# A change to a kernel

A Trainium2 kernel in raw Bass for eight cores. Each change is traced through the code before it is run; then its result is given, and at the end why.

## The inputs

From the reference program:

~~~python
kernel_name = 'mk_sandwich_d1_jaxref_2048_acc702'
def setup_inputs(seed: int = 0):
    np.random.seed(seed)
    _w = jnp.asarray
    def _L0_attn_setup():
        import jax, jax.numpy as jnp
        import numpy as np
        B, L, C, K = (4, 1024, 32, 64)
        key = jax.random.key(seed)
        k1, k2, k3, k4, k5 = jax.random.split(key, 5)
        scale = 1.0 / np.sqrt(K)
        return {'x': jax.random.normal(k1, (B, L, C * K), dtype=jnp.float32), 'Wqkv': jax.random.normal(k2, (C, K, 3 * K), dtype=jnp.float32) * scale, 'bqkv': jax.random.normal(k3, (C, 3 * K), dtype=jnp.float32) * 0.02, 'Wout': jax.random.normal(k4, (K, K), dtype=jnp.float32) * scale, 'bout': jax.random.normal(k5, (K,), dtype=jnp.float32) * 0.02}
    _L0_attn_in = _L0_attn_setup()
    def _L0_ffn_setup():
        import jax, jax.numpy as jnp
        import numpy as np
        DIM_IN = 2048
        DIM_HIDDEN = 8192
        key = jax.random.key(seed)
        k_x, k_g, k_u, k_d = jax.random.split(key, 4)
        s_in = 1.0 / np.sqrt(DIM_IN)
        s_hid = 1.0 / np.sqrt(DIM_HIDDEN)
        x = jax.random.normal(k_x, (4, 2048, DIM_IN), dtype=jnp.float32)
        w_gate = jax.random.uniform(k_g, (DIM_HIDDEN, DIM_IN), jnp.float32, -s_in, s_in)
        w_up = jax.random.uniform(k_u, (DIM_HIDDEN, DIM_IN), jnp.float32, -s_in, s_in)
        w_down = jax.random.uniform(k_d, (DIM_IN, DIM_HIDDEN), jnp.float32, -s_hid, s_hid)
        return {'x': x, 'w_gate': w_gate, 'w_up': w_up, 'w_down': w_down}
    _L0_ffn_in = _L0_ffn_setup()
    _d = {
        "L0_attn_x": _L0_attn_in["x"],
        "L0_attn_Wqkv": _L0_attn_in["Wqkv"],
        "L0_attn_bqkv": _L0_attn_in["bqkv"],
        "L0_attn_Wout": _L0_attn_in["Wout"],
        "L0_attn_bout": _L0_attn_in["bout"],
        "L0_ffn_w_gate": _L0_ffn_in["w_gate"],
        "L0_ffn_w_up": _L0_ffn_in["w_up"],
        "L0_ffn_w_down": _L0_ffn_in["w_down"],
    }
    _x0 = _d["L0_attn_x"]
    _d["L0_attn_x"] = jax.random.normal(jax.random.fold_in(jax.random.key(seed), 1), (4, 4096, 2048), dtype=_x0.dtype)
    del _x0
    return _d
~~~

## The kernel

This version passes the check below. Parts that the changes do not touch are left out, as marked.

~~~python
import numpy as np
import concourse.bass as bass
import concourse.mybir as mybir
from concourse.bass_utils import run_bass_kernel_spmd
F32 = mybir.dt.float32
BF16 = mybir.dt.bfloat16
AF = mybir.ActivationFunctionType
ALU = mybir.AluOpType
NCORES = 8
D = 2048
HID = 8192
TOK = 2048
T = 128
NC = TOK // T
W = 512
NW = TOK // W
# ... lines 17 to 23 stand in the diff
NR = 4
NCAST = 8
def atoms(g):
    s = g - FFN0
    if s < 0 or s >= 64 * NW:
        return []
    w, r = divmod(s, 64)
    return [(w, a) for a in range(3 * r // 2, 3 * (r + 1) // 2)]
def piece(a):
    if a < 32:
        return "gu", 0, a
    if a < 48:
        return "down", 0, a - 32
    if a < 80:
        return "gu", 1, a - 16
    return "down", 1, a - 80
def build_program():
    nc = bass.Bass("TRN2", target_bir_lowering=False)
    xH = nc.dram_tensor("xH", [TOK, D], F32, kind="ExternalInput").ap()
# ... lines 43 to 52 left out
    x2h = nc.dram_tensor("x2h", [TOK, D], BF16, kind="Internal").ap()
    xnh = nc.dram_tensor("xnh", [TOK, D], BF16, kind="Internal").ap()
    yT = nc.dram_tensor("yT", [D, TOK], F32, kind="ExternalOutput").ap()
    yv = yT.rearrange("(fp p) tok -> p fp tok", p=128)
    A_ = nc.alloc_sbuf_tensor
# ... lines 58 to 68 left out
    xb_sb = [A_(f"xb_sb{i}", [128, NFT * T], BF16) for i in range(NX)]
    sq_sb = A_("sq_sb", [128, NFT * T], BF16)
    xn1_sb = A_("xn1_sb", [128, NFT * T], BF16)
    es_sb = A_("es_sb", [128, NE * 4096], BF16)
    q_sb = [A_(f"q_sb{i}", [128, 16 * T], BF16) for i in range(2)]
    k_sb = [A_(f"k_sb{i}", [128, 32 * T], BF16) for i in range(2)]
    v_sb = [A_(f"v_sb{i}", [128, 16 * T], BF16) for i in range(2)]
# ... lines 76 to 79 left out
    ao_sb = A_("ao_sb", [128, NFT * T], BF16)
    a_sb = {n: A_(f"a_sb{n}", [128, T], BF16) for n in (1, 2, 3)}
    b_sb = {n: A_(f"b_sb{n}", [128, T], BF16) for n in (1, 2, 3)}
    mean_sb = A_("mean_sb", [128, T], F32)
    msq_sb = A_("msq_sb", [128, T], F32)
    var_sb = A_("var_sb", [128, T], F32)
    xn2_sb = A_("xn2_sb", [128, 4 * NFT * T], BF16)
    gated_sb = A_("gated_sb", [128, 32 * W], BF16)
    y2_sb = A_("y2_sb", [128, NFT * W], BF16)
    e1_sb = A_("e1_sb", [128, W], F32)
    m_sb = [A_(f"m_sb{i}", [128, W], BF16) for i in range(2)]
    sqw_sb = [A_(f"sqw_sb{i}", [128, W], BF16) for i in range(2)]
    x2s_sb = [A_(f"x2s_sb{i}", [128, W], BF16) for i in range(2)]
    outs_sb = A_("outs_sb", [128, W], F32)
    a4_sb = A_("a4_sb", [128, W], BF16)
    b4_sb = A_("b4_sb", [128, W], BF16)
    mean4_sb = A_("mean4_sb", [128, W], F32)
    P_ = nc.alloc_psum_tensor
    fps = [P_(f"fps{i}", [128, 512], F32) for i in range(4)]
    acc = [P_(f"acc{i}", [128, 512], F32) for i in range(2)]
    mps = [P_(f"mps{i}", [128, 512], F32) for i in range(2)]
    xn2v = xn2_sb.ap().rearrange("p (c f t) -> p c f t", c=4, f=NFT)
    aov = ao_sb.ap().rearrange("p (f t) -> p f t", f=NFT)
    def es(n):
        return es_sb.ap()[:, (n % NE) * 4096:(n % NE + 1) * 4096]
    S_ = nc.alloc_semaphore
    d_wq, d_wout, d_bias = S_("d_wq"), S_("d_wout"), S_("d_bias")
# ... lines 107 to 115 stand in the diff
    d_end = [S_(f"d_end{i}") for i in range(8)]
    p_st = {n: S_(f"p_st{n}") for n in (1, 2, 3)}
    p_qkv, p_acc, p_tile, p_st4 = S_("p_qkv"), S_("p_acc"), S_("p_tile"), S_("p_st4")
    a_sq = {n: S_(f"a_sq{n}") for n in (1, 2, 3)}
    a_rs = {n: S_(f"a_rs{n}") for n in (1, 2, 3)}
    a_qkv, a_ao, a_exp, a_rz = S_("a_qkv"), S_("a_ao"), S_("a_exp"), S_("a_rz")
    a_sig, a_y2, a_sq4, a_rs4 = S_("a_sig"), S_("a_y2"), S_("a_sq4"), S_("a_rs4")
    v_init = S_("v_init")
# ... lines 124 to 132 stand in the diff
        o = 2 * 4096 + 1024 * (dt % 8)
# ... lines 134 to 143 stand in the diff
                tensor.matmul(out=mps[bank].ap()[:, 0:T], lhsT=ones_sb.ap(),
                              rhs=src.ap()[:, ft * T:(ft + 1) * T],
                              start=(ft == 0), stop=(ft == NFT - 1), skip_group_check=True)
            tensor.wait_ge(a_sq[k], c + 1)
            for ft in range(NFT):
                mm = tensor.matmul(out=mps[bank].ap()[:, T:2 * T], lhsT=ones_sb.ap(),
                                   rhs=sq_sb.ap()[:, ft * T:(ft + 1) * T],
                                   start=(ft == 0), stop=(ft == NFT - 1), skip_group_check=True)
            mm.then_inc(p_st[k], 1)
        def in_stats(c):
            tensor.wait_ge(d_x[c % NX], x_count(c))
            if c == 0:
                tensor.wait_ge(v_init, 1)
            else:
                tensor.wait_ge(a_qkv, 8 * c)
            stats(1, c, xb_sb[c % NX], 0)
        def out_stats(c):
            tensor.wait_ge(a_ao, 4 * c + 4)
# ... lines 162 to 187 stand in the diff
                        cp, r0, r1, blk = 4 * u + i, 64 * b, 64 * b + 64, 16
                    else:
                        cp, r0, r1 = 8 * (u % 2) + 4 * b + i, 0, 128
                        blk = 0 if u < 6 else 32
                    mm = tensor.matmul(
                        out=mps[b].ap()[:, i * T:(i + 1) * T],
                        lhsT=wq_sb.ap()[r0:r1, (blk + cp) * 128:(blk + cp + 1) * 128],
                        rhs=xn1_sb.ap()[r0:r1, cp * T:(cp + 1) * T],
                        start=True, stop=True)
            mm.then_inc(p_qkv, 1)
        def accumulate(n):
            half, jj = n // 8, n % 8
            tensor.wait_ge(v_p, n + 1)
            if jj == 0:
                if n == 0:
                    tensor.wait_ge(d_wout, 16)
                else:
                    tensor.wait_ge(a_ao, 2 * half)
            pv = es(n).rearrange("p (j m s t) -> p j s m t", j=2, m=16, s=2)
# ... lines 207 to 210 left out
                            out=acc[mh].ap()[64 * par:64 * par + 64, :],
                            lhsT=wout_sb.ap()[:, 64 * par:64 * par + 64],
                            rhs=pv[:, j, par, 8 * mh:8 * mh + 8, :],
                            start=(jj == 0 and j == 0), stop=(jj == 7 and j == 1),
                            tile_position=(0, 64 * par), skip_group_check=True)
            mm.then_inc(p_acc, 1)
        def stats4(w, dt):
            tensor.wait_ge(v_y2, 16 * w + dt + 1)
            tensor.matmul(out=fps[2].ap(), lhsT=ones_sb.ap(),
                          rhs=y2_sb.ap()[:, dt * W:(dt + 1) * W],
                          start=(dt == 0), stop=(dt == NFT - 1))
            tensor.wait_ge(a_sq4, 16 * w + dt + 1)
            tensor.matmul(out=fps[3].ap(), lhsT=ones_sb.ap(), rhs=sqw_sb[dt % 2].ap(),
                          start=(dt == 0), stop=(dt == NFT - 1)).then_inc(p_st4, 1)
        def gate_up(w, a, h):
            n = 64 * w + h
            fb = 2 * (h % 2)
            for i in range(2):
                t = 192 * w + 2 * a + i
# ... lines 230 to 237 stand in the diff
                    tensor.wait_ge(v_gated, n - 1)
                if h == 32:
                    tensor.wait_ge(a_y2, 16 * w + 15 + i)
                elif h == 0 and w > 0:
                    tensor.wait_ge(v_y2, 16 * (w - 1) + 15 + i)
                elif h == 1 and w > 0:
                    tensor.wait_ge(v_ln4, 4 * (w - 1) + 3)
                for ft in range(NFT):
                    mm = tensor.matmul(out=fps[fb + i].ap(),
                                       lhsT=ring_sb[t % NR].ap()[:, ft * 128:(ft + 1) * 128],
                                       rhs=xn2v[:, :, ft, :],
                                       start=(ft == 0), stop=(ft == NFT - 1))
                mm.then_inc(p_tile, 1)
        def down(w, a, hh, dt):
            for i in range(2):
                t = 192 * w + 2 * a + i
                tensor.wait_ge(d_ring[t % NR], 16 * (t // NR + 1))
                if i == 0:
                    if dt == 0:
                        tensor.wait_ge(v_gated, 64 * w + 32 * hh + 31)
                    elif dt >= 2 and hh == 0:
                        tensor.wait_ge(a_y2, 16 * w + dt - 1)
                    elif dt >= 2:
                        tensor.wait_ge(v_y2, 16 * w + dt - 1)
                for sh in range(16):
# ... lines 263 to 265 left out
                    mm = tensor.matmul(out=fps[dt % 2].ap(),
                                       lhsT=ring_sb[t % NR].ap()[:, sh * 128:(sh + 1) * 128],
                                       rhs=gated_sb.ap()[:, ht * W:(ht + 1) * W],
                                       start=(ht == 0), stop=(ht == 31))
                mm.then_inc(p_tile, 1)
# ... lines 271 to 273 left out
            kind, hh, i = piece(a)
            if kind == "gu":
                gate_up(w, a, i)
                if i == 0 and w > 0:
                    stats4(w - 1, 14)
                    stats4(w - 1, 15)
            else:
                down(w, a, hh, i)
        in_stats(0)
        for u in range(8):
            qkv(0, u)
        for g in range(NSTEP):
            c, k = divmod(g, 16)
            if 2 <= g < NOP + 2:
                accumulate(g - 2)
            at = atoms(g)
            if at:
                ffn(*at[0])
# ... lines 292 to 305 stand in the diff
        stats4(NW - 1, 14)
        stats4(NW - 1, 15)
    def dve_program(vector):
        vector.memset(ones_sb.ap(), 1.0).then_inc(v_init, 1)
        vector.memset(cst_sb.ap()[:, 0:1], EPS)
        vector.memset(cst_sb.ap()[:, 1:2], 1.0).then_inc(v_init, 1)
        def norm_math(k, c):
            sem, n0, bank = v_ln[k], 4 * c, 1 if k == 3 else 0
            vector.wait_ge(p_st[k], c + 1)
            vector.tensor_scalar_mul(out=mean_sb.ap(), in0=mps[bank].ap()[:, 0:T],
                                     scalar1=1.0 / D).then_inc(sem, 1)
            vector.wait_ge(sem, n0 + 1)
            vector.tensor_mul(out=msq_sb.ap(), in0=mean_sb.ap(), in1=mean_sb.ap()).then_inc(sem, 1)
            vector.wait_ge(sem, n0 + 2)
            vector.scalar_tensor_tensor(out=var_sb.ap(), in0=mps[bank].ap()[:, T:2 * T],
                                        scalar=1.0 / D, in1=msq_sb.ap(), op0=ALU.mult,
# ... lines 322 to 335 stand in the diff
            q = q_sb[c % 2].ap().rearrange("p (j t) -> p j t", j=16)[:, 2 * jj:2 * jj + 2, ts]
            k = k_sb[c % 2].ap().rearrange("p (e t) -> p e t", e=32)[:, :, ts]
            s = es(n).rearrange("p (j e t) -> p j e t", j=2, e=32)
            if n % 16 == 0:
                vector.wait_ge(a_qkv, 8 * c + 6)
            if n >= NE:
                vector.wait_ge(p_acc, n - NE + 1)
            vector.tensor_tensor(out=s, in0=q.unsqueeze(2).broadcast_to([128, 2, 32, 64]),
                                 in1=k.unsqueeze(1).broadcast_to([128, 2, 32, 64]),
                                 op=ALU.mult).then_inc(v_s, 1)
        def row_sums(n):
            e = es(n).rearrange("p (j x) -> p j x", j=2)
            z = zs_sb.ap().rearrange("p (j x) -> p j x", j=2)
            vector.wait_ge(a_exp, n + 1)
            vector.tensor_add(out=z, in0=e[:, :, 0:1024], in1=e[:, :, 1024:2048]).then_inc(v_z, 1)
            for i, ww in enumerate((512, 256, 128)):
                vector.wait_ge(v_z, 5 * n + 1 + i)
                vector.tensor_add(out=z[:, :, 0:ww], in0=z[:, :, 0:ww],
# ... lines 354 to 359 left out
        def weigh(n):
# ... lines 361 to 366 left out
            if n % 16 == 0:
                vector.wait_ge(a_qkv, 8 * c + 8)
# ... lines 369 to 374 left out
            vector.tensor_tensor(out=p, in0=p,
                                 in1=u.unsqueeze(2).broadcast_to([128, 2, 32, 64]),
                                 op=ALU.mult).then_inc(v_p, 1)
        def gated(w, h):
# ... lines 379 to 383 left out
            vector.wait_ge(p_tile, 192 * w + 2 * (h + 16 * (h // 32)) + 2)
            vector.wait_ge(v_t1, n + 1)
            if h == 32:
                vector.wait_ge(p_tile, 192 * w + 96)
            elif h == 0 and w > 0:
                vector.wait_ge(p_tile, 192 * w)
            vector.tensor_mul(out=gated_sb.ap()[:, hs * W:(hs + 1) * W],
                              in0=m_sb[pb].ap(), in1=fps[fb + 1].ap()).then_inc(v_gated, 1)
        def add_half(w, dt):
            y = y2_sb.ap()[:, dt * W:(dt + 1) * W]
            vector.wait_ge(p_tile, 192 * w + 160 + 2 * dt + 2)
            if dt == 0:
                vector.wait_ge(a_y2, 16 * w + 16)
            vector.tensor_add(out=y, in0=y, in1=fps[dt % 2].ap()).then_inc(v_y2, 1)
        def out_math(w):
            n0 = 4 * w
            vector.wait_ge(p_st4, 16 * w + 16)
            vector.tensor_scalar_mul(out=mean4_sb.ap(), in0=fps[2].ap(),
                                     scalar1=1.0 / D).then_inc(v_ln4, 1)
            vector.wait_ge(v_ln4, n0 + 1)
            vector.tensor_mul(out=e1_sb.ap(), in0=mean4_sb.ap(),
                              in1=mean4_sb.ap()).then_inc(v_ln4, 1)
            vector.wait_ge(v_ln4, n0 + 2)
            vector.scalar_tensor_tensor(out=e1_sb.ap(), in0=fps[3].ap(), scalar=1.0 / D,
                                        in1=e1_sb.ap(), op0=ALU.mult,
# ... lines 409 to 433 stand in the diff
                gated(w, i)
                if i == 0 and w > 0:
                    out_math(w - 1)
                elif i == 1 and w > 0:
                    out_shift(w - 1)
            elif hh == 1:
# ... lines 440 to 445 stand in the diff
            if k == 1 and c + 1 < NC:
# ... lines 447 to 454 stand in the diff
            if late:
                ffn(*late[0])
            if g < NOP:
                row_sums(g)
            if 1 <= g <= NOP:
                weigh(g - 1)
# ... lines 461 to 478 stand in the diff
            scalar.activation(out=sq_sb.ap(), in_=src.ap(), func=AF.Square).then_inc(a_sq[k], 1)
        def in_squares(c):
# ... lines 481 to 510 stand in the diff
            scalar.wait_ge(p_qkv, 8 * c + u + 1)
            if c == 0 and u == 0:
                scalar.wait_ge(d_bias, 64)
            if c >= 2:
                if u == 0:
                    scalar.wait_ge(v_s, 16 * (c - 1))
                elif u == 6:
                    scalar.wait_ge(v_u, 16 * (c - 1))
            for b in range(2):
                for i in range(4):
                    if u < 4:
                        e = 2 * (4 * u + i) + b
                        dst, bias, col = k_sb[c % 2], bk_sb, e
                    else:
                        cp = 8 * (u % 2) + 4 * b + i
                        dst, bias, col = (q_sb[c % 2], bq_sb, cp) if u < 6 else (v_sb[c % 2], bv_sb, cp)
                    op = scalar.activation(out=dst.ap()[:, col * T:(col + 1) * T],
                                           in_=mps[b].ap()[:, i * T:(i + 1) * T],
                                           func=AF.Identity, bias=bias.ap()[:, col:col + 1])
            op.then_inc(a_qkv, 1)
# ... lines 531 to 537 stand in the diff
                    in_=acc[mh].ap().rearrange("p (m t) -> p m t", m=8), func=AF.Identity,
                    bias=bo_sb.ap()[:, 0:1]).then_inc(a_ao, 1)
        def exps(n):
            scalar.wait_ge(v_s, n + 1)
            scalar.activation(out=es(n), in_=es(n), func=AF.Exp, scale=0.125).then_inc(a_exp, 1)
        def inv_z(n):
            scalar.wait_ge(v_z, 5 * n + 5)
            if n >= 2:
                scalar.wait_ge(v_u, n - 1)
            scalar.activation(out=rz_sb[n % 2].ap(), in_=zf_sb[n % 2].ap(),
                              func=AF.Ln).then_inc(a_rz, 1)
            scalar.wait_ge(a_rz, 2 * n + 1)
            scalar.activation(out=rz_sb[n % 2].ap(), in_=rz_sb[n % 2].ap(), func=AF.Exp,
                              scale=-1.0).then_inc(a_rz, 1)
        def sigmoid(w, h):
            n, pb, fb = 64 * w + h, h % 2, 2 * (h % 2)
            scalar.wait_ge(p_tile, 192 * w + 2 * (h + 16 * (h // 32)) + 1)
            if n >= 1:
                scalar.wait_ge(a_sig, 3 * n)
            if h == 1 and w > 0:
                scalar.wait_ge(a_rs4, 2 * w)
            scalar.activation(out=e1_sb.ap(), in_=fps[fb].ap(), func=AF.Exp,
                              scale=-1.0).then_inc(a_sig, 1)
            scalar.wait_ge(a_sig, 3 * n + 1)
            scalar.activation(out=e1_sb.ap(), in_=e1_sb.ap(), func=AF.Ln,
                              bias=1.0).then_inc(a_sig, 1)
            scalar.wait_ge(a_sig, 3 * n + 2)
            if n >= 2:
                scalar.wait_ge(v_gated, n - 1)
            scalar.activation(out=m_sb[pb].ap(), in_=e1_sb.ap(), func=AF.Exp,
                              scale=-1.0).then_inc(a_sig, 1)
# ... lines 569 to 575 stand in the diff
            scalar.wait_ge(v_y2, 16 * w + dt + 1)
            if 16 * w + dt >= 2:
                scalar.wait_ge(p_st4, 16 * w + dt - 1)
            scalar.activation(out=sqw_sb[dt % 2].ap(), in_=y2_sb.ap()[:, dt * W:(dt + 1) * W],
                              func=AF.Square).then_inc(a_sq4, 1)
        def rstd4(w):
            scalar.wait_ge(v_ln4, 4 * w + 3)
            scalar.activation(out=e1_sb.ap(), in_=e1_sb.ap(), func=AF.Ln,
# ... lines 584 to 590 stand in the diff
            kind, hh, i = piece(a)
            if kind == "gu":
                if i == 0 and w > 0:
                    out_squares4(w - 1, 15)
                sigmoid(w, i)
                if i == 0 and w > 0:
                    rstd4(w - 1)
            elif hh == 0:
                keep_half(w, i)
            elif i >= 1:
                out_squares4(w, i - 1)
        in_squares(0)
        rstd(1, 0)
        for u in range(8):
            qkv(0, u)
        exps(0)
        for g in range(NSTEP):
            c, k = divmod(g, 16)
            if k == 0 and c + 1 < NC:
                in_squares(c + 1)
            elif k == 1 and c + 1 < NC:
                rstd(1, c + 1)
            if 1 <= c <= NC:
                if k == 2:
# ... lines 615 to 626 stand in the diff
            if g < NOP:
                inv_z(g)
            if k == 1 and 1 <= c <= NC:
                attn_out(c - 1, 1)
# ... lines 631 to 639 stand in the diff
        out_squares4(NW - 1, 15)
        rstd4(NW - 1)
# ... lines 642 to 648 stand in the diff
            kind, hh, i = piece(t // 2)
            if kind == "gu":
                src = (wgT if t % 2 == 0 else wuT)[i * 128:(i + 1) * 128, :]
            else:
                r0 = ((2 * hh + t % 2) * 16 + i) * 128
                src = wdT[r0:r0 + 128, :]
            if t >= NCAST:
# ... lines 656 to 776 stand in the diff
            sync.dma_start(out=sb.ap(), in_=dr).then_inc(d_bias, 16)
        def tile(t):
            i = t % 192
            if t < 192:
                sync.wait_ge(d_cast[t % NCAST], 16 * (t // NCAST + 1))
            if t >= NR:
                sync.wait_ge(p_tile, t - NR + 1)
            sync.dma_start(out=ring_sb[t % NR].ap(),
# ... lines 785 to 818 stand in the diff
            sync.wait_ge(d_end[i], 32)
    with nc.Block() as block:
        @block.tensor
        def _(tensor):
            pe_program(tensor)
        @block.vector
        def _(vector):
            dve_program(vector)
        @block.scalar
        def _(scalar):
            act_program(scalar)
        @block.gpsimd
        def _(gpsimd):
            pool_program(gpsimd)
        @block.sync
        def _(sync):
            sp_program(sync)
    return nc
_PROG = [None]
def _host_inputs(L0_attn_x, L0_attn_Wqkv, L0_attn_bqkv, L0_attn_Wout,
# ... lines 839 to 873 left out
    bq = np.ascontiguousarray(np.concatenate(
        [qpart[0::2].T, qpart[1::2].T], axis=0))
    bv = np.ascontiguousarray(np.concatenate(
        [vpart[0::2].T, vpart[1::2].T], axis=0))
    bk = np.ascontiguousarray(np.concatenate([kpart.T, kpart.T], axis=0))
# ... lines 879 to 881 left out
    for i in range(NCORES):
        xs = xt[i * TOK:(i + 1) * TOK]
        xHc = np.ascontiguousarray(
            xs.reshape(NC, T, NFT, 128).transpose(0, 3, 2, 1)
# ... lines 886 to 893 left out
def kernel(L0_attn_x, L0_attn_Wqkv, L0_attn_bqkv, L0_attn_Wout, L0_attn_bout,
# ... lines 895 to 901 left out
    parts = [np.asarray(r["yT"]).T for r in res.results]
    out = np.concatenate(parts, axis=0).reshape(4, 4096, D)
    return np.ascontiguousarray(out, dtype=np.float32)
~~~

## The check

Each version is built for the chip and then run in the instruction-level simulator with its race detector on. The run must end, and the outputs must be finite and agree with the reference within bounds. A version can fail by a data race, a semaphore race, a deadlock, NaN or inf, wrong values, a read of memory that it has not written, or a refusal by the build. The simulator fills memory that was never written with NaN and refuses most reads of bytes that still belong to an earlier tile.

## Change 1, to the kernel above

~~~diff
--- before.py
+++ after.py
@@ -17,7 +17,7 @@
 NFT = D // 128
 EPS = 1e-5
 NOP = 256
-FFN0 = 75
+FFN0 = 70
 NSTEP = FFN0 + 64 * NW
 NE = 4
 NX = 4
@@ -107,9 +107,9 @@
     d_x = [S_(f"d_x{i}") for i in range(NX)]
     d_cast = [S_(f"d_cast{i}") for i in range(NCAST)]
     d_ring = [S_(f"d_ring{i}") for i in range(NR)]
-    d_spill = S_("d_spill")
-    d_stage = [S_(f"d_stage{i}") for i in range(4)]
-    d_xn2 = [S_(f"d_xn2{i}") for i in range(4)]
+    d_spill = [S_(f"d_spill{i}") for i in range(NX)]
+    d_stage = [S_(f"d_stage{i}") for i in range(3)]
+    d_xn2 = [S_(f"d_xn2{i}") for i in range(3)]
     d_res = [S_(f"d_res{i}") for i in range(2)]
     d_out = S_("d_out")
     d_last = [S_(f"d_last{i}") for i in range(4)]
@@ -124,9 +124,8 @@
     v_ln = {n: S_(f"v_ln{n}") for n in (1, 2, 3)}
     v_s, v_z, v_u, v_p = S_("v_s"), S_("v_z"), S_("v_u"), S_("v_p")
     v_t1, v_gated, v_y2, v_ln4 = S_("v_t1"), S_("v_gated"), S_("v_y2"), S_("v_ln4")
-    v_fin = S_("v_fin")
-    g_xn1, g_x2, g_xn2, g_fin = S_("g_xn1"), S_("g_x2"), S_("g_xn2"), S_("g_fin")
-    g_end = S_("g_end")
+    v_xn1, v_x2, v_xn2 = S_("v_xn1"), S_("v_x2"), S_("v_xn2")
+    v_fin, v_end = S_("v_fin"), S_("v_end")
     def x_count(c):
         return 16 * (c // NX + 1)
     def end_slot(dt):
@@ -134,10 +133,8 @@
         return es_sb.ap()[:, o:o + 1024].bitcast(F32)
     def end_x2(dt):
         return es_sb.ap()[:, 0:2 * 4096].rearrange("p (c f t) -> p c f t", c=4, f=NFT)[:, :, dt, :]
-    def on_pool(dt):
-        return dt % 3 == 2
-    def end_count(dt):
-        return sum(on_pool(i) == on_pool(dt) for i in range(dt + 1))
+    def direct(c):
+        return c < 4 or c % 4 == 3
     def pe_program(tensor):
         def stats(k, c, src, bank):
             for ft in range(NFT):
@@ -162,26 +159,24 @@
             tensor.wait_ge(a_qkv, min(8 * (c + 2), 8 * NC))
             stats(3, c, ao_sb, 1)
         def res_stats(c):
-            tensor.wait_ge(g_x2, 3 * c + 3)
+            tensor.wait_ge(v_x2, 3 * c + 3)
             if c + 2 < NC:
-                tensor.wait_ge(a_qkv, 8 * (c + 2) + 1)
+                tensor.wait_ge(v_ln[1], 4 * (c + 2) + 3)
             elif c == NC - 1:
                 tensor.wait_ge(v_ln[2], 4 * (c - 1) + 3)
             stats(2, c, xb_sb[c % NX], 0)
         def qkv(c, u):
             if u == 0:
-                tensor.wait_ge(g_xn1, 2 * c + 2)
-                tensor.wait_ge(v_ln[1], 4 * c + 3)
+                tensor.wait_ge(v_xn1, 2 * c + 2)
                 if c == 0:
                     tensor.wait_ge(d_wq, 16)
                 elif c == 1:
                     tensor.wait_ge(a_qkv, 8)
                 else:
                     tensor.wait_ge(v_ln[3], 4 * (c - 2) + 3)
+                    tensor.wait_ge(v_ln[2], 4 * (c - 2) + 3)
             else:
                 tensor.wait_ge(a_qkv, 8 * c + u)
-                if u == 1 and c >= 2:
-                    tensor.wait_ge(v_ln[2], 4 * (c - 2) + 3)
             for i in range(4):
                 for b in range(2):
                     if u < 4:
@@ -230,8 +225,10 @@
                 tensor.wait_ge(d_ring[t % NR], 16 * (t // NR + 1))
                 if i == 0:
                     if h == 0:
-                        for cl in range(4):
-                            tensor.wait_ge(d_xn2[cl], 16 * (w + 1))
+                        if w > 0:
+                            for cl in range(3):
+                                tensor.wait_ge(d_xn2[cl], 16 * w)
+                        tensor.wait_ge(v_xn2, 2 * (4 * w + 4))
                     if n >= 2:
                         tensor.wait_ge(v_t1, n - 1)
                 elif n >= 2:
@@ -292,14 +289,12 @@
             if c + 1 < NC:
                 if k == 0:
                     in_stats(c + 1)
-                elif k == 5:
-                    qkv(c + 1, 0)
-                elif 8 <= k < 15:
+                elif 7 <= k < 15:
                     qkv(c + 1, k - 7)
             if 1 <= c <= NC:
                 if k == 2:
                     out_stats(c - 1)
-                elif k == 6:
+                elif k == 4:
                     res_stats(c - 1)
             if len(at) > 1:
                 ffn(*at[1])
@@ -322,14 +317,42 @@
                                         op1=ALU.subtract).then_inc(sem, 1)
         def norm_shift(k, c):
             vector.wait_ge(a_rs[k], 2 * c + 2)
-            if k == 1 and c > 0:
-                vector.wait_ge(g_xn1, 2 * c)
-            elif k == 3 and c > 0:
-                vector.wait_ge(g_x2, 3 * c)
-            elif k == 2 and c > 0:
-                vector.wait_ge(g_xn2, 2 * c)
             vector.tensor_mul(out=b_sb[k].ap(), in0=mean_sb.ap(),
                               in1=a_sb[k].ap()).then_inc(v_ln[k], 1)
+        def bc(t):
+            return t.ap().unsqueeze(1).broadcast_to([128, NFT, T])
+        def normed_in(c):
+            xb = xb_sb[c % NX].ap().rearrange("p (f t) -> p f t", f=NFT)
+            xn = xn1_sb.ap().rearrange("p (f t) -> p f t", f=NFT)
+            vector.wait_ge(d_x[c % NX], x_count(c))
+            if c >= 1:
+                vector.wait_ge(p_qkv, 8 * c)
+            vector.tensor_mul(out=xn, in0=xb, in1=bc(a_sb[1])).then_inc(v_xn1, 1)
+            vector.wait_ge(v_xn1, 2 * c + 1)
+            vector.wait_ge(v_ln[1], 4 * c + 4)
+            vector.tensor_sub(out=xn, in0=xn, in1=bc(b_sb[1])).then_inc(v_xn1, 1)
+        def residual(c):
+            xb = xb_sb[c % NX].ap().rearrange("p (f t) -> p f t", f=NFT)
+            vector.wait_ge(p_st[3], c + 1)
+            vector.tensor_mul(out=aov, in0=aov, in1=bc(a_sb[3])).then_inc(v_x2, 1)
+            vector.wait_ge(v_x2, 3 * c + 1)
+            vector.wait_ge(v_ln[3], 4 * c + 4)
+            vector.tensor_sub(out=aov, in0=aov, in1=bc(b_sb[3])).then_inc(v_x2, 1)
+            vector.wait_ge(v_x2, 3 * c + 2)
+            vector.tensor_add(out=xb, in0=xb, in1=aov).then_inc(v_x2, 1)
+        def normed_res(c):
+            xb = xb_sb[c % NX].ap().rearrange("p (f t) -> p f t", f=NFT)
+            if direct(c):
+                xn = xn2v[:, c % 4]
+                if c >= 4:
+                    vector.wait_ge(p_tile, 192 * (c // 4 - 1) + 160)
+            else:
+                xn = sq_sb.ap().rearrange("p (f t) -> p f t", f=NFT)
+                vector.wait_ge(p_st[2], c + 1)
+            vector.tensor_mul(out=xn, in0=xb, in1=bc(a_sb[2])).then_inc(v_xn2, 1)
+            vector.wait_ge(v_xn2, 2 * c + 1)
+            vector.wait_ge(v_ln[2], 4 * c + 4)
+            vector.tensor_sub(out=xn, in0=xn, in1=bc(b_sb[2])).then_inc(v_xn2, 1)
         def scores(n):
             c, half, jj = n // 16, n // 8 % 2, n % 8
             ts = slice(64 * half, 64 * half + 64)
@@ -409,25 +432,37 @@
                                         op1=ALU.subtract).then_inc(v_ln4, 1)
         def out_shift(w):
             vector.wait_ge(a_rs4, 2 * w + 2)
-            if w > 0:
-                vector.wait_ge(g_fin, 48 * w)
             vector.tensor_mul(out=b4_sb.ap(), in0=mean4_sb.ap(),
                               in1=a4_sb.ap()).then_inc(v_ln4, 1)
+        def final(w, dt):
+            n = 16 * w + dt
+            y = y2_sb.ap()[:, dt * W:(dt + 1) * W]
+            if dt == 0:
+                vector.wait_ge(v_ln4, 4 * w + 4)
+            vector.tensor_mul(out=y, in0=y, in1=a4_sb.ap()).then_inc(v_fin, 1)
+            vector.wait_ge(v_fin, 3 * n + 1)
+            vector.tensor_sub(out=y, in0=y, in1=b4_sb.ap()).then_inc(v_fin, 1)
+            vector.wait_ge(v_fin, 3 * n + 2)
+            vector.wait_ge(d_res[dt % 2], 16 * (n // 2 + 1))
+            if n >= 1:
+                vector.wait_ge(d_out, 16 * n)
+            vector.tensor_add(out=outs_sb.ap(), in0=x2s_sb[dt % 2].ap(),
+                              in1=y).then_inc(v_fin, 1)
         def last_tile(dt):
-            n0 = 3 * (end_count(dt) - 1)
             y = y2_sb.ap()[:, dt * W:(dt + 1) * W]
-            vector.tensor_mul(out=y, in0=y, in1=a4_sb.ap()).then_inc(v_fin, 1)
-            vector.wait_ge(v_fin, n0 + 1)
-            vector.tensor_sub(out=y, in0=y, in1=b4_sb.ap()).then_inc(v_fin, 1)
-            vector.wait_ge(v_fin, n0 + 2)
-            if dt < 2:
+            if dt == 0:
+                vector.wait_ge(v_ln4, 4 * NW)
                 for i in range(4):
                     vector.wait_ge(d_last[i], 16)
+            vector.tensor_mul(out=y, in0=y, in1=a4_sb.ap()).then_inc(v_end, 1)
+            vector.wait_ge(v_end, 3 * dt + 1)
+            vector.tensor_sub(out=y, in0=y, in1=b4_sb.ap()).then_inc(v_end, 1)
+            vector.wait_ge(v_end, 3 * dt + 2)
             if dt >= 8:
                 vector.wait_ge(d_end[dt % 8], 16)
             vector.tensor_add(out=end_slot(dt).rearrange("p (c t) -> p c t", c=4),
                               in0=y.rearrange("p (c t) -> p c t", c=4),
-                              in1=end_x2(dt)).then_inc(v_fin, 1)
+                              in1=end_x2(dt)).then_inc(v_end, 1)
         def ffn(w, a):
             kind, hh, i = piece(a)
             if kind == "gu":
@@ -440,6 +475,7 @@
                 add_half(w, i)
         norm_math(1, 0)
         norm_shift(1, 0)
+        normed_in(0)
         scores(0)
         for g in range(NSTEP):
             c, k = divmod(g, 16)
@@ -447,8 +483,12 @@
                 norm_math(1, c + 1)
             elif k == 3 and 1 <= c <= NC:
                 norm_math(3, c - 1)
-            elif k == 7 and 1 <= c <= NC:
+            elif k == 4 and 1 <= c <= NC:
+                residual(c - 1)
+            elif k == 5 and 1 <= c <= NC:
                 norm_math(2, c - 1)
+            elif k == 6 and 1 <= c <= NC:
+                normed_res(c - 1)
             if g + 1 < NOP:
                 scores(g + 1)
             late = atoms(g - 1)[1:]
@@ -461,18 +501,21 @@
             at = atoms(g)
             if at:
                 ffn(*at[0])
+            w, r = divmod(g - FFN0, 64)
+            if 1 <= w < NW and 4 <= r < 20:
+                final(w - 1, r - 4)
             if k == 1 and c + 1 < NC:
                 norm_shift(1, c + 1)
+                normed_in(c + 1)
             elif k == 3 and 1 <= c <= NC:
                 norm_shift(3, c - 1)
-            elif k == 7 and 1 <= c <= NC:
+            elif k == 5 and 1 <= c <= NC:
                 norm_shift(2, c - 1)
         ffn(*atoms(NSTEP - 1)[1])
         out_math(NW - 1)
         out_shift(NW - 1)
         for dt in range(NFT):
-            if not on_pool(dt):
-                last_tile(dt)
+            last_tile(dt)
     def act_program(scalar):
         scalar.wait_ge(v_init, 2)
         def squares(k, c, src):
@@ -481,30 +524,38 @@
             scalar.wait_ge(d_x[c % NX], x_count(c))
             if c >= 1:
                 scalar.wait_ge(p_st[1], c)
-            if c >= 3:
+            if c >= 3 and direct(c - 3):
                 scalar.wait_ge(p_st[2], c - 2)
+            elif c >= 3:
+                scalar.wait_ge(d_stage[(c - 3) % 4], 16 * ((c - 3) // 4))
             squares(1, c, xb_sb[c % NX])
         def out_squares(c):
             scalar.wait_ge(p_st[1], min(c + 3, NC))
-            if c >= 1:
-                scalar.wait_ge(p_st[2], c)
+            if c + 2 >= NC:
+                scalar.wait_ge(d_stage[(c - 1) % 4], 16 * ((c - 1) // 4))
             scalar.wait_ge(a_ao, 4 * c + 4)
             squares(3, c, ao_sb)
         def res_squares(c):
-            scalar.wait_ge(g_x2, 3 * c + 3)
+            scalar.wait_ge(v_x2, 3 * c + 3)
+            scalar.dma_start(out=x2h[c * 128:(c + 1) * 128, :],
+                             in_=xb_sb[c % NX].ap()).then_inc(d_spill[c % NX], 16)
             scalar.wait_ge(p_st[3], c + 1)
             squares(2, c, xb_sb[c % NX])
+        def stage(c):
+            scalar.wait_ge(v_xn2, 2 * c + 2)
+            scalar.dma_start(out=xnh[c * 128:(c + 1) * 128, :],
+                             in_=sq_sb.ap()).then_inc(d_stage[c % 4], 16)
         def rstd(k, c):
             scalar.wait_ge(v_ln[k], 4 * c + 3)
             scalar.activation(out=var_sb.ap(), in_=var_sb.ap(), func=AF.Ln,
                               bias=EPS).then_inc(a_rs[k], 1)
             scalar.wait_ge(a_rs[k], 2 * c + 1)
             if k == 1 and c > 0:
-                scalar.wait_ge(g_xn1, 2 * c)
+                scalar.wait_ge(v_xn1, 2 * c)
             elif k == 3 and c > 0:
-                scalar.wait_ge(g_x2, 3 * c)
+                scalar.wait_ge(v_x2, 3 * c)
             elif k == 2 and c > 0:
-                scalar.wait_ge(g_xn2, 2 * c)
+                scalar.wait_ge(v_xn2, 2 * c)
             scalar.activation(out=a_sb[k].ap(), in_=var_sb.ap(), func=AF.Exp,
                               scale=-0.5).then_inc(a_rs[k], 1)
         def qkv(c, u):
@@ -531,7 +582,7 @@
         def attn_out(c, half):
             scalar.wait_ge(p_acc, 16 * c + 8 * half + 8)
             if half == 0 and c > 0:
-                scalar.wait_ge(g_x2, 3 * c)
+                scalar.wait_ge(v_x2, 3 * c)
             for mh in range(2):
                 scalar.activation(
                     out=aov[:, 8 * mh:8 * mh + 8, 64 * half:64 * half + 64],
@@ -569,7 +620,7 @@
         def keep_half(w, dt):
             scalar.wait_ge(p_tile, 192 * w + 64 + 2 * dt + 2)
             if w > 0:
-                scalar.wait_ge(g_fin, 3 * (16 * (w - 1) + dt) + 3)
+                scalar.wait_ge(v_fin, 3 * (16 * (w - 1) + dt) + 3)
             scalar.activation(out=y2_sb.ap()[:, dt * W:(dt + 1) * W], in_=fps[dt % 2].ap(),
                               func=AF.Copy).then_inc(a_y2, 1)
         def out_squares4(w, dt):
@@ -584,7 +635,7 @@
                               bias=EPS).then_inc(a_rs4, 1)
             scalar.wait_ge(a_rs4, 2 * w + 1)
             if w > 0:
-                scalar.wait_ge(g_fin, 48 * w)
+                scalar.wait_ge(v_fin, 48 * w)
             scalar.activation(out=a4_sb.ap(), in_=e1_sb.ap(), func=AF.Exp,
                               scale=-0.5).then_inc(a_rs4, 1)
         def ffn(w, a):
@@ -615,12 +666,15 @@
                     out_squares(c - 1)
                 elif k == 3:
                     rstd(3, c - 1)
-                elif k == 6:
-                    res_squares(c - 1)
-                elif k == 7:
+                elif k == 5:
                     rstd(2, c - 1)
             if g + 1 < NOP:
                 exps(g + 1)
+            if 1 <= c <= NC:
+                if k == 4:
+                    res_squares(c - 1)
+                elif k == 6 and not direct(c - 1):
+                    stage(c - 1)
             at = atoms(g)
             if at:
                 ffn(*at[0])
@@ -631,9 +685,7 @@
             if k == 9 and c < NC:
                 attn_out(c, 0)
             if c + 1 < NC:
-                if k == 5:
-                    qkv(c + 1, 0)
-                elif 8 <= k < 15:
+                if 7 <= k < 15:
                     qkv(c + 1, k - 7)
             if len(at) > 1:
                 ffn(*at[1])
@@ -642,7 +694,8 @@
     def pool_program(gpsimd):
         def load_x(c):
             if c >= NX:
-                gpsimd.wait_ge(d_stage[c % 4], 16 * (c // 4))
+                gpsimd.wait_ge(d_spill[c % NX], 16 * (c // NX))
+                gpsimd.wait_ge(v_xn2, 2 * (c - NX + 1))
             gpsimd.dma_start(out=xb_sb[c % NX].ap(),
                              in_=xH[c * 128:(c + 1) * 128, :]).then_inc(d_x[c % NX], 16)
         def cast(t):
@@ -656,121 +709,36 @@
                 gpsimd.wait_ge(d_cast[t % NCAST], 16 * (t // NCAST))
             gpsimd.dma_start(out=wc[t * 128:(t + 1) * 128, :],
                              in_=src).then_inc(d_cast[t % NCAST], 16)
-        def bc(t):
-            return t.ap().unsqueeze(1).broadcast_to([128, NFT, T])
-        def normed_in(c):
-            xb = xb_sb[c % NX].ap().rearrange("p (f t) -> p f t", f=NFT)
-            xn = xn1_sb.ap().rearrange("p (f t) -> p f t", f=NFT)
-            gpsimd.wait_ge(a_rs[1], 2 * c + 2)
-            gpsimd.wait_ge(d_x[c % NX], x_count(c))
-            if c >= 1:
-                gpsimd.wait_ge(p_qkv, 8 * c)
-            gpsimd.tensor_tensor(out=xn, in0=xb, in1=bc(a_sb[1]), op=ALU.mult).then_inc(g_xn1, 1)
-            gpsimd.wait_ge(g_xn1, 2 * c + 1)
-            gpsimd.wait_ge(v_ln[1], 4 * c + 4)
-            gpsimd.tensor_tensor(out=xn, in0=xn, in1=bc(b_sb[1]),
-                                 op=ALU.subtract).then_inc(g_xn1, 1)
-        def residual(c):
-            xb = xb_sb[c % NX].ap().rearrange("p (f t) -> p f t", f=NFT)
-            gpsimd.wait_ge(a_rs[3], 2 * c + 2)
-            gpsimd.wait_ge(p_st[3], c + 1)
-            gpsimd.tensor_tensor(out=aov, in0=aov, in1=bc(a_sb[3]), op=ALU.mult).then_inc(g_x2, 1)
-            gpsimd.wait_ge(g_x2, 3 * c + 1)
-            gpsimd.wait_ge(v_ln[3], 4 * c + 4)
-            gpsimd.tensor_tensor(out=aov, in0=aov, in1=bc(b_sb[3]),
-                                 op=ALU.subtract).then_inc(g_x2, 1)
-            gpsimd.wait_ge(g_x2, 3 * c + 2)
-            gpsimd.tensor_tensor(out=xb, in0=xb, in1=aov, op=ALU.add).then_inc(g_x2, 1)
-            gpsimd.wait_ge(g_x2, 3 * c + 3)
-            gpsimd.dma_start(out=x2h[c * 128:(c + 1) * 128, :],
-                             in_=xb_sb[c % NX].ap()).then_inc(d_spill, 16)
-        def normed_res(c):
-            xb = xb_sb[c % NX].ap().rearrange("p (f t) -> p f t", f=NFT)
-            gpsimd.wait_ge(a_rs[2], 2 * c + 2)
-            gpsimd.wait_ge(p_st[2], c + 1)
-            gpsimd.wait_ge(d_spill, 16 * (c + 1))
-            gpsimd.tensor_tensor(out=xb, in0=xb, in1=bc(a_sb[2]), op=ALU.mult).then_inc(g_xn2, 1)
-            gpsimd.wait_ge(g_xn2, 2 * c + 1)
-            gpsimd.wait_ge(v_ln[2], 4 * c + 4)
-            gpsimd.tensor_tensor(out=xb, in0=xb, in1=bc(b_sb[2]),
-                                 op=ALU.subtract).then_inc(g_xn2, 1)
-            gpsimd.wait_ge(g_xn2, 2 * c + 2)
-            gpsimd.dma_start(out=xnh[c * 128:(c + 1) * 128, :],
-                             in_=xb_sb[c % NX].ap()).then_inc(d_stage[c % 4], 16)
         def fetch_res(w, dt):
             n = 16 * w + dt
             if n >= 2:
-                gpsimd.wait_ge(g_fin, 3 * (n - 2) + 3)
+                gpsimd.wait_ge(v_fin, 3 * (n - 2) + 3)
             src = x2h[w * W:(w + 1) * W, dt * 128:(dt + 1) * 128].rearrange("(c p) t -> p c t", p=128)
             gpsimd.dma_start(out=x2s_sb[dt % 2].ap().rearrange("p (c t) -> p c t", c=4),
                              in_=src).then_inc(d_res[dt % 2], 16)
-        def final(w, dt):
-            n = 16 * w + dt
-            y = y2_sb.ap()[:, dt * W:(dt + 1) * W]
-            if dt == 0:
-                gpsimd.wait_ge(v_ln4, 4 * w + 4)
-            gpsimd.tensor_tensor(out=y, in0=y, in1=a4_sb.ap(), op=ALU.mult).then_inc(g_fin, 1)
-            gpsimd.wait_ge(g_fin, 3 * n + 1)
-            gpsimd.tensor_tensor(out=y, in0=y, in1=b4_sb.ap(), op=ALU.subtract).then_inc(g_fin, 1)
-            gpsimd.wait_ge(g_fin, 3 * n + 2)
-            gpsimd.wait_ge(d_res[dt % 2], 16 * (n // 2 + 1))
-            if n >= 1:
-                gpsimd.wait_ge(d_out, 16 * n)
-            gpsimd.tensor_tensor(out=outs_sb.ap(), in0=x2s_sb[dt % 2].ap(), in1=y,
-                                 op=ALU.add).then_inc(g_fin, 1)
-            gpsimd.wait_ge(g_fin, 3 * n + 3)
+        def write_out(w, dt):
+            gpsimd.wait_ge(v_fin, 3 * (16 * w + dt) + 3)
             gpsimd.dma_start(out=yv[:, dt:dt + 1, w * W:(w + 1) * W],
                              in_=outs_sb.ap().unsqueeze(1)).then_inc(d_out, 16)
-        def last_tile(dt):
-            n0 = 3 * (end_count(dt) - 1)
-            y = y2_sb.ap()[:, dt * W:(dt + 1) * W]
-            if n0 == 0:
-                gpsimd.wait_ge(v_ln4, 4 * NW)
-                for i in range(4):
-                    gpsimd.wait_ge(d_last[i], 16)
-            gpsimd.tensor_tensor(out=y, in0=y, in1=a4_sb.ap(), op=ALU.mult).then_inc(g_end, 1)
-            gpsimd.wait_ge(g_end, n0 + 1)
-            gpsimd.tensor_tensor(out=y, in0=y, in1=b4_sb.ap(), op=ALU.subtract).then_inc(g_end, 1)
-            gpsimd.wait_ge(g_end, n0 + 2)
-            if dt >= 8:
-                gpsimd.wait_ge(d_end[dt % 8], 16)
-            gpsimd.tensor_tensor(out=end_slot(dt).rearrange("p (c t) -> p c t", c=4),
-                                 in0=y.rearrange("p (c t) -> p c t", c=4), in1=end_x2(dt),
-                                 op=ALU.add).then_inc(g_end, 1)
         load_x(0)
         gpsimd.dma_start(out=wq_sb.ap(), in_=wqkv_d).then_inc(d_wq, 16)
         load_x(1)
         gpsimd.dma_start(out=wout_sb.ap(), in_=wout_d).then_inc(d_wout, 16)
-        load_x(2)
-        load_x(3)
-        normed_in(0)
-        done = 8
-        for t in range(done):
+        x_after = {8: 2, 20: 3, 52: 4, 88: 5, 120: 6, 152: 7, 180: 8}
+        for t in range(192):
             cast(t)
-        for g in range(NSTEP):
-            c, k = divmod(g, 16)
-            if k == 2 and c + 1 < NC:
-                normed_in(c + 1)
-            if 1 <= c <= NC:
-                if k == 4:
-                    residual(c - 1)
-                elif k == 8:
-                    normed_res(c - 1)
-                elif k == 10 and c + 3 < NC:
-                    load_x(c + 3)
-            for _ in range(1 if g < FFN0 else 2):
-                if done < 192:
-                    cast(done)
-                    done += 1
-            w, r = divmod(g - FFN0, 64)
-            if 1 <= w < NW:
-                if 4 <= r < 20:
-                    final(w - 1, r - 4)
-                if 2 <= r < 18:
-                    fetch_res(w - 1, r - 2)
-        for dt in range(NFT):
-            if on_pool(dt):
-                last_tile(dt)
+            if t in x_after:
+                load_x(x_after[t])
+        for w in range(1, NW):
+            for c in range(4 * w + 5, min(4 * w + 7, NC)):
+                load_x(c)
+            fetch_res(w - 1, 0)
+            for dt in range(NFT):
+                if dt + 1 < NFT:
+                    fetch_res(w - 1, dt + 1)
+                write_out(w - 1, dt)
+            for c in range(4 * w + 7, min(4 * w + 9, NC)):
+                load_x(c)
         gpsimd.wait_ge(d_out, 16 * 16 * (NW - 1))
     def sp_program(sync):
         for sb, dr in ((bq_sb, bq_d), (bk_sb, bk_d), (bv_sb, bv_d), (bo_sb, bo_d)):
@@ -785,34 +753,27 @@
                            in_=wc[i * 128:(i + 1) * 128, :]).then_inc(d_ring[t % NR], 16)
         def normed(w, cl):
             c = 4 * w + cl
-            if w > 0:
-                sync.wait_ge(p_tile, 192 * (w - 1) + 160)
-            sync.wait_ge(d_stage[cl], 16 * (w + 1))
+            sync.wait_ge(p_tile, 192 * (w - 1) + 160)
+            sync.wait_ge(d_stage[cl], 16 * w)
             sync.dma_start(out=xn2_sb.ap()[:, cl * 2048:(cl + 1) * 2048],
                            in_=xnh[c * 128:(c + 1) * 128, :]).then_inc(d_xn2[cl], 16)
         for t in range(NR):
             tile(t)
-        for cl in range(4):
-            normed(0, cl)
         for t in range(NR, 192 * NW):
             w, i = divmod(t, 192)
-            if i == 0:
-                normed(w, 3)
             tile(t)
             if i == 160 + NR and w + 1 < NW:
                 for cl in range(3):
                     normed(w + 1, cl)
-        sync.wait_ge(d_spill, 16 * NC)
+        for i in range(NX):
+            sync.wait_ge(d_spill[i], 16 * (NC // NX))
         sync.wait_ge(p_acc, NOP)
         for i in range(4):
             c = NC - 4 + i
             sync.dma_start(out=es_sb.ap()[:, i * 2048:(i + 1) * 2048],
                            in_=x2h[c * 128:(c + 1) * 128, :]).then_inc(d_last[i], 16)
         for dt in range(NFT):
-            if on_pool(dt):
-                sync.wait_ge(g_end, 3 * end_count(dt))
-            else:
-                sync.wait_ge(v_fin, 3 * end_count(dt))
+            sync.wait_ge(v_end, 3 * dt + 3)
             sync.dma_start(out=yv[:, dt:dt + 1, (NW - 1) * W:NW * W],
                            in_=end_slot(dt).unsqueeze(1)).then_inc(d_end[dt % 8], 16)
         for i in range(8):
~~~

### Trace

1. Hunks in order.
- FFN0 75→70; NSTEP = 70+256 = 326.
- d_spill becomes one per xb slot; d_stage and d_xn2 shrink to 3; g_* become v_xn1, v_x2, v_xn2, v_fin, v_end.
- `direct(c)`: c<4 or c%4==3 is normalised straight into xn2_sb.
- PE: new waits in res_stats, qkv and gate_up; qkv(c+1,0) moves to k=7, res_stats to k=4.
- DVE: takes over normed_in, residual, normed_res, final and all of last_tile.
- ACT: issues the x2h spill and xnh staging DMAs; in_squares and out_squares get new waits; the order of k=4..7 changes.
- Pool: only DMAs. SP: `normed` for w≥1, cl 0..2.

2. Index check: d_stage has 3 entries but is indexed `[(c - 3) % 4]` and `[c % 4]`. stage runs only for non-direct c, so c%4 is 0..2. in_squares takes the index only when c-3 is not direct. out_squares: c+2>=16 gives c=14, 15, so c-1 = 13, 14, residues 1, 2. No index reaches 3.

3. d_stage counts: non-direct c=4 is the first on d_stage[0] and reaches 16; the wait 16*(4//4)=16. c=12: 48, wait 48. SP normed(w,cl) waits 16*w: w=1 is c=4, 16. d_xn2[cl] at h==0 of w waits 16*w. All agree.

4. sq_sb writers: in_squares, out_squares, res_squares (ACT) and normed_res non-direct (DVE).
- Step g=16c+k handles tile c-1 as residual and c+1 as input. Order on sq: k=0 in_squares(c+1), k=2 out_squares(c-1), k=4 res_squares(c-1), k=6 normed_res(c-1), stage.
- in_squares(c+1) at the next round, cc=c+2, waits on cc-3=c-1: p_st[2]≥c if direct, else the stage DMA done. Correct for that tile.
- out_squares(c-1) waits p_st[1]≥min(c+2,NC), that is in_stats(c+1) finished. For c-1=14, no in_squares follows; p_st[1]≥16 is stale, so stage(13) is awaited instead. For 15, stage(14).
- res_squares waits p_st[3]≥c+1, after out stats. normed_res non-direct waits p_st[2]≥c+1.
Each overwrite follows the last reader.

5. mps banks. stats(1) uses bank 0, stats(3) bank 1, stats(2) bank 0, and qkv both.
- in_stats(c+1) at k=0 waits a_qkv≥8(c+1): qkv(c+1) is not yet issued, and qkv(c) drained. Bank 0 also held stats(2) of c-2, read by norm_math(2,c-2); qkv(c,0) waited v_ln[2]≥4(c-2)+3, earlier on PE. Closed.
- res_stats(t) at k=4 waits v_ln[1]≥4(t+2)+3 with t+2=c+1: norm_math(1,c+1) has read bank 0. For t=14, c=15: c+2=16, neither branch. Bank 0 then: qkv(15) units, read by ACT; out_stats(14) on PE waits a_qkv≥min(128,128), drained. norm_math(1,15) precedes qkv(15). norm_math(2,13) was waited by qkv(15,0). For t=15 waits v_ln[2] of 14. Closed.
- out_stats(t) on bank 1: a_qkv≥8(t+2), so qkv(c) is drained. norm_math(3,t-1) precedes through qkv(c,0) waiting v_ln[3]≥4(c-2)+3, c-2=t-1. For t=15, c=16, no qkv(16): norm_math(3,14) was at g=15*16+35=... round c=15, whose result feeds a_rs[3], residual(14), and v_x2, which res_stats(14) waited for on PE earlier. Closed.
- qkv(c+1,0) at k=7 waits v_ln[3] and v_ln[2] for c-1, produced at k=3 and 5. It also waits v_xn1≥2(c+1)+2, after norm_math(1,c+1). Closed.

6. mean_sb, var_sb and a_sb sharing. DVE norm_math(1) and norm_shift(1) fall at k=1, (3) at k=3, (2) at k=5. norm_math writes var_sb after ACT's rstd: norm_shift waits a_rs 2c+2 in the same step, so var is read before reuse. mean_sb: norm_shift reads mean, then DVE waits v_ln[k]≥4c+4 in normed_in, residual or normed_res before the next norm_math writes. msq likewise. b_sb[k]: norm_shift(1,c+1) overwrites after normed_in(c)'s subtract on DVE; v_xn1≥2(c+1) is waited on by rstd(1,c+1) (transitively through a_rs). normed_in's multiply needs a_sb: norm_shift waited a_rs just before. Residual at k=4 reads a_sb[3], waited in norm_shift(3) at k=3.

7. Deadlock by step order. PE at g: accumulate(g-2), then an atom, then stats. DVE at k=1: norm_math(1,c+1) waits in_stats at k=0, which PE reaches after its atom of the prior step. ACT at k=1: rstd(1,c+1) precedes exps, matching DVE.
- k=2: PE out_stats(c-1) waits a_sq[3]; ACT does that early at k=2 and waits a_ao 4c: attn_out(c-1,1) at ACT k=1 end, waiting p_acc for accumulate(16c-1), at PE g=16c+1. Good.
- k=3: norm_math(3) waits out_stats, PE k=2. rstd(3) on ACT is early at k=3; DVE's norm_math is early too.
- k=4: DVE residual; ACT exps then res_squares waits v_x2, set early on DVE. PE res_stats waits the same. DVE k=5 norm_math(2) waits p_st[2], PE k=4 after its first atom. ACT k=5 rstd(2) waits DVE's early norm_math; ACT must have finished k=4's atom, which PE feeds before res_stats.
- k=6: normed_res non-direct needs p_st[2], present. ACT stage waits v_xn2, early on DVE k=6.
- k=7: qkv(c+1,0) waits v_xn1 from k=1. k=7..14 gives u=0..7; PE and ACT match, while in_squares(c+1) at k=0 precedes.

8. First FFN: atom at g=70 (c=4,k=6), gate_up(0,0,0) waits v_xn2≥8: normed_res(3), c-1=3 at g=70 early on DVE, before DVE's ffn. PE at 70 issues that atom; normed_res(3) needs v_ln[2] shift at g=69 and residual at 68, both fed by PE g≤68. DVE row_sums and weigh at 69 need only earlier things. ACT at 70: stage is skipped for direct 3. No cycle. For w=1, s=64, g=134 = 16*8+6: normed_res(7) waits p_tile≥160, and gate_up needs v_xn2≥16. PE atoms through g=133 cover all 192 tiles. Likewise g=198, 262 for tiles 11, 15.

9. xn2 slot overwrite: direct c=7 waits p_tile≥160; gate/up of window 0 ends at atom 79, tile 160. Down tiles 160..191 do not read xn2. For cl 0..2 SP waits 160 too. xnh: the staged data is awaited by d_stage. SP issues normed(1,*) at i=164 after tile(164), which waits p_tile≥161; d_stage for c=6 comes at g=118, well before window 0's end. Closed.

10. x loads. Pool load_x(c) waits d_spill[slot]≥16(c//4) and v_xn2≥2(c-3): tile c-4 normalised, spill finished. xb's other readers: stats(2,c-4) on PE and res_squares on ACT read xb. For a direct tile, normed_res does not wait p_st[2] in itself, but a_sb[2] depends on norm_math(2), which waits p_st[2], itself after a_sq[2]. Closed. Initially load_x(2) after cast 8, load_x(3) after 20.
Which stall could the cast order cause? cast(t) waits are partly unprinted (`if t >= NCAST` waits its own earlier cast). load_x(8) after t=180 waits v_xn2≥10, tile 4 at g=86; in-order Pool then issues casts 181..191. Tiles up to 180 feed atoms up to 90, g about 70+60=130. load_x(7) after t=152 waits v_xn2≥8, g=70. load_x(6) waits tile 2 (g=54), load_x(5) tile 1 (g=38), load_x(4) tile 0 (g=22). x4 is needed at g=48, x5 g=64, x6 g=80, x7 g=96, x8 g=112; all waits precede. No cycle.

11. Later loads: w=1: c=9,10 wait tiles 5,6 (g=102,118); needed at in_squares g=128,144. Then fetch_res and write_out for window 0, finals at g=138..153, then c=11,12. load 11 waits tile 7 (g=134), needed at g=160. load 12 waits tile 8, g=150, needed at g=176. w=2: c=13,14 wait tiles 9,10 (g=166,182), needed g=192,208; finals g=202..217; load 13 precedes. load 15 waits tile 11 at g=198, but comes after write_out(1,15), g=217; needed at g=224. Each available in time.

12. fetch_res reads x2h for w-1: final stats long past, but its order after the spills? Pool waited d_spill via load_x: w=1 needs tiles 0..3 spilled: load 4..7 did that. w=2 window 1 tiles 4..7: loads 8..11. w=3 window 2, tiles 8..11: loads 12..15, and range(17, 16) is empty. Loads 12..15 waited tiles 8..11. Closed exactly. End: SP waits all four d_spill at 64.

13. final buffers: x2s written by fetch n waits v_fin 3(n-2)+3; outs waits d_out 16n; write_out waits v_fin. Pool order fetch(dt+1), write(dt): fetch(dt+1) waits final(dt-1), no cycle. y2 rewritten by keep_half(w), waiting v_fin. PE stats4 and out_squares4 completed before out_math. b4 written by out_shift after DVE's earlier finals; a4 by rstd4 waits v_fin 48w. final at r=4: out_shift runs at atom h=1, r=0. Closed. DVE finals wait d_out through Pool, which may sit in load_x(13)/(14) whose tiles are earlier. Closed.

14. d_spill and d_stage incs come from ACT, one in flight per semaphore. d_spill slot increments: next spill follows the load that waited. d_stage[i]: next is four tiles later, after in_squares's wait. The DMA of xb needs v_x2, waited. The ACT spill reads xb while res_squares also reads only. normed_res no longer writes xb.

15. The moved DVE multiplies use bf16 SBUF operands of one start partition, with a legal broadcast. The riskiest new access is the non-direct write of sq_sb, closed by `vector.wait_ge(p_st[2], c + 1)` and the d_stage waits. The trace forecasts a pass; the remaining risk is an ordering not exposed by printed lines.

Verdict before the run: it passes the check (chance of passing: 77 in 100).

### Result

The version passed the check. It also gave the right result on a Trainium2 chip.

## Why change 1 passed

A near version failed with a data race:

~~~text
RaceCondition: Single-core race (core 0)
WRITE(sq_sb) without proper synchronization with prior op READ(sq_sb) that updates d_stage1 to 48, but this WRITE only waited on d_stage1 >= 32. The prior op is SDMA packets on HWDGE queue of Activation (qActDynamicHW) engines 0,1,2,3,4,5,6,7,8,9,10,11,12,13,14,15 (#21 on engine 0).
Prior Instruction I-31130 : ACT DMACopy out=[dt.bfloat16@xnh_set+3407872:[[2048, 128], [1, 2048]]] in=[dt.bfloat16@sq_sb_set:[[2048, 128], [1, 2048]]] queue=qActDynamicHW mode=Copy oob_is_err=True cce_op=AluOpType.bypass single_packet=False ant_dge_precooked=True  update:S[d_stage1]+=16
[cut]
~~~

From that version to this one:

~~~diff
--- before.py
+++ after.py
@@ -532,4 +532,6 @@
         def out_squares(c):
             scalar.wait_ge(p_st[1], min(c + 3, NC))
+            if c + 2 >= NC:
+                scalar.wait_ge(d_stage[(c - 1) % 4], 16 * ((c - 1) // 4))
             scalar.wait_ge(a_ao, 4 * c + 4)
             squares(3, c, ao_sb)
~~~

The weakest place is the scratch buffer `sq_sb`. For a tile that is not direct, `normed_res` now writes the normed tile there, and ACT's `stage` sends it out by DMA. The transfer still reads `sq_sb` after ACT has moved on, so the next square needs a wait on its count.

Through most of the run `in_squares` carries that wait: `scalar.wait_ge(d_stage[(c - 3) % 4], 16 * ((c - 3) // 4))`. The last call, `in_squares(15)`, covers tile 12. No `in_squares(16)` exists, so the next writer after `stage(13)` is `out_squares(14)`. Its `p_st[1]` wait, `min(c + 3, NC)` = 16, says nothing about that DMA.

The two added lines close it: for c = 14 they wait for `d_stage[1]` ≥ 48, for c = 15 for `d_stage[2]` ≥ 48.

The near version lacks exactly these lines, and its message fits. The DMA's offset 3407872 is 13 × 128 × 2048, so tile 13; tiles 5, 9 and 13 bring `d_stage1` to 48. On ACT the only wait for 32 is that of `in_squares(12)`, for tile 9; SP's `normed(2, 1)` also waits for 32, but it writes `xn2_sb`, not `sq_sb`. The part of the message shown does not name the writer; in the code the first one after `stage(13)` is `out_squares(14)`, the call that the added lines guard. The rule, that an engine's overwrite must be ordered after the completion of the DMA that reads the bytes, here by a wait for its full count, comes from the message; that only the full count shows a DMA complete, and not a part of it, is on the Trainium skill's page on DMA.

The trace in hindsight. The forecast was right, and by the right cause: step 4 named the overwrite of `sq_sb` after the staging DMA, and that tiles 14 and 15 need stage(13) and stage(14) awaited. Step 2 had the residues 1 and 2.

False in step 5: "g=15*16+35"; `norm_math(3, 14)` runs at k = 3, so 15*16+3 = 243. Also wrong there as written is "c=15: c+2=16": 15 is the round, while the argument of `res_stats` is 14, and 14+2 = 16; the conclusion, neither branch, holds. False in step 10: "cast(t) waits are partly unprinted"; the kernel and the diff together print all of `cast`, its one wait being `gpsimd.wait_ge(d_cast[t % NCAST], 16 * (t // NCAST))`. False in step 13: "out_shift runs at atom h=1, r=0"; r = 0 holds atom 0 alone, h = 1 comes at r = 1, still before r = 4.

The pass settles the deadlock questions of steps 7 to 11 for the simulator; the chip run was correct as well.

To carry over. When a scratch buffer gains a DMA reader whose completion is awaited by a later step of a pipeline, check the last tiles, where that step no longer runs, for another writer that must take over the wait.
